# A change to a kernel

A Trainium2 kernel in raw Bass. Each change is traced through the code before it is run; then its result is given, and at the end why.

## The inputs

The reference program's inputs, by name, type and shape:

~~~text
x: float32 [6250, 64]
src: int32 [206250]
dst: int32 [206250]
edge_type_8: int32 [206250]
edge_weight: float32 [206250]
L0_gnn_conv_W: float32 [4, 64, 64]
L0_gnn_conv_b: float32 [4, 64]
L0_gnn_att_W: float32 [4, 1, 128]
L0_gnn_conv_nw: float32 [4, 64]
L0_gnn_conv_nb: float32 [4, 64]
L0_gnn_hid_W: float32 [4, 64, 64]
L0_gnn_hid_b: float32 [4, 64]
L0_gnn_hid_nw: float32 [4, 64]
L0_gnn_hid_nb: float32 [4, 64]
L1_gnn_head_w: float32 [64]
L1_gnn_head_b: float32 [1]
L1_gnn_tail_w: float32 [64]
L1_gnn_tail_b: float32 [1]
L1_gnn_rel_w: float32 [8]
L2_gnn_W1_root: float32 [64, 64]
L2_gnn_W1_rel: float32 [64, 64]
L2_gnn_b1: float32 [64]
L2_gnn_W2_root: float32 [64, 64]
L2_gnn_W2_rel: float32 [64, 64]
L2_gnn_b2: float32 [64]
~~~

## The kernel

This version passes the check below. Parts that the changes do not touch are left out, as marked.

~~~python
from contextlib import ExitStack
import concourse.bass as bass
from concourse import mybir
F32 = mybir.dt.float32
BF16 = mybir.dt.bfloat16
U8 = mybir.dt.uint8
FP8 = mybir.dt.float8e4
I32 = mybir.dt.int32
U16 = mybir.dt.uint16
ALU = mybir.AluOpType
ACT = mybir.ActivationFunctionType
AX = mybir.AxisListType.X
P = 128
N = 6250
# ... lines 15 to 20 left out
TF = 1620
EP = P * TF
LAYERS = 4
NTYPES = 8
CH = 27
NCH = TF // CH
OR = 4
PB = 9
NBK = CH // PB
TC = 108
LO = 112
H1 = 7
# ... lines 33 to 38 stand in the diff
NREC = EP // KC
KCOL = -(-NREC // P)
NRB = 74
NDB = NRB // 2
UC = 8
GU = KC // UC
HC = 2 * UC
HS = P // HC
PART = 4
EVERY = PART // 4
# ... lines 49 to 51 left out
PHASES = [(1, 5), (5, 10), (10, NCH // OR)]
# ... lines 53 to 68 left out
assert NRB * P == E // KC + N and NDB % 2 == 1 and TF % CH == 0 and TF % TC == 0 and NCH % OR == 0
def gnn(nc, x_in, src, dst, etype, eweight, conv_W, conv_b, att_W, conv_nw, conv_nb, hid_W, hid_b, hid_nw, hid_nb,
        head_w, head_b, tail_w, tail_b, rel_w, W1_root, W1_rel, b1, W2_root, W2_rel, b2, out):
    with ExitStack() as ctx:
        def sb(name, shape, dt=F32):
            return ctx.enter_context(nc.sbuf_tensor(name, shape, dt))
        def sem(name):
            return ctx.enter_context(nc.semaphore(name))
# ... lines 77 to 82 left out
        digit_rows = dram("digit_rows", (3, TF, P), U8)
        onehots = dram("onehots", (NCH, P, CH * P), U8)
# ... lines 85 to 88 left out
        rel_d = dram("rel_d", (P, TF))
# ... lines 90 to 101 left out
        cont = space[:, 22600:24220]
# ... lines 103 to 122 left out
        lastc = sb("lastc", [P, 1])
        row_a = sb("row_a", [1, P])
        row_b = sb("row_b", [1, P + 1])
        rowc = sb("rowc", [1, 4, P])
        nextc = sb("nextc", [P, 1])
        carry = sb("carry", [P, 1])
# ... lines 129 to 154 left out
        VF = V[:, :, :].rearrange("p j f -> p (j f)")
        SQ = flats[:, :, :].rearrange("p a t -> p (a t)")[:, 0:NB * F].rearrange("p (j f) -> p j f", f=F)
        peF, zF = flats[:, 0, :], flats[:, 1, :]
        junk = VF[:, 1400:1400 + TF]
# ... lines 159 to 163 left out
        srcFi = view(0, TF, I32)
        dstFi = view(TF, TF, I32)
        srcF = view(2 * TF, TF)
        at = 4 * TF
# ... lines 168 to 170 left out
        digits8 = view(at, 3 * (TF // TC) * P // 4, U8).rearrange("p (k x) -> p k x", k=3); at += 3 * (TF // TC) * P // 4
        assert at <= 19360
        srcR = VF[0:TC, 0:(TF // TC) * P]
        dig = [arena[0:TC, at + i * (TF // TC) * P:at + (i + 1) * (TF // TC) * P] for i in range(3)]
        bcast = view(at + TT, OR * CH * P // 4, U8).rearrange("p (h e) -> p h e", h=OR)
        dstrows = view(0, NB * P, I32)
        assert at + TT + OR * CH * P // 4 <= 19360 and at + 3 * (TF // TC) * P <= 19360
# ... lines 178 to 209 left out
        etyI = view(3456, TF, I32)
        rel_of = view(3456 + TF, TF)
        rel_sum = view(3456 + 2 * TF, TF)
# ... lines 213 to 215 left out
        ohb = share(0, OR * CH * P // 4, U8).rearrange("p (h e) -> p h e", h=OR)
        ohr = view(0, OR * CH * P // 4, U8).rearrange("p (h e) -> p h e", h=OR)
        rowbox = share(3840, 3 * P).rearrange("p (h e) -> p h e", h=3)
        lo8 = share(6780, TF // 4, U8)
        padi = share(8400, P, I32)[0:16, :]
        signs = share(4224, TT)
        hi8 = share(6780 + TF // 4, TF // 4, U8)
        d16 = share(6780 + TF // 2, TF // 2, U16)
# ... lines 224 to 239 left out
        pb = [psum[:, i, :] for i in range(8)]
        tb = [pb[6], pb[7]]
        thirds = [psum[:, i, 0:3 * F].rearrange("p (k f) -> p f k", k=3) for i in range(2)]
        memz = sem("memz"); padz = sem("padz"); padded = sem("padded"); loaded = sem("loaded")
        consts = sem("consts"); identz = sem("identz")
        low_ready = sem("low_ready"); low_psum = sem("low_psum"); low_copied = sem("low_copied")
        low_stored = sem("low_stored")
        rows_ready = sem("rows_ready")
        w_psum = sem("w_psum")
# ... lines 249 to 255 stand in the diff
        xt_init = sem("xt_init"); heads_found = sem("heads_found"); ety_loaded = sem("ety_loaded")
        x_ready = sem("x_ready"); xt_psum = sem("xt_psum"); xt_copied = sem("xt_copied")
# ... lines 258 to 264 stand in the diff
        scan_ready = sem("scan_ready"); scan_stored = sem("scan_stored"); ends_gathered = [sem(f"ends_gathered{g}") for g in range(len(PARTS))]
# ... lines 266 to 279 stand in the diff
        w_kept = sem("w_kept"); codes_stored = sem("codes_stored"); w_stored = sem("w_stored"); w_split = sem("w_split"); w_first = sem("w_first"); w_rest = sem("w_rest"); cw_loaded = [sem("cw_loaded0"), sem("cw_loaded1")]
        hi_made = sem("hi_made"); codes_ready = sem("codes_ready"); hot_ready = sem("hot_ready")
        adj_psum = sem("adj_psum"); adj_made = sem("adj_made"); wgt_psum = sem("wgt_psum"); wgt_made = sem("wgt_made")
        mixed = sem("mixed"); rowt_ready = sem("rowt_ready"); slot_rows = sem("slot_rows"); slots_copied = sem("slots_copied")
        spot_ready = sem("spot_ready"); spotted = sem("spotted"); summed = sem("summed"); half_summed = sem("half_summed")
        adj_stored = [sem("adj_stored0"), sem("adj_stored1")]
        ones_back = sem("ones_back"); split_ready = sem("split_ready"); adj_loaded = [sem("adj_loaded0"), sem("adj_loaded1")]
        cast_act = sem("cast_act"); cast_dve = sem("cast_dve"); applied = sem("applied"); row_ready = sem("row_ready")
        place_ready = sem("place_ready"); placed = sem("placed"); merged = sem("merged")
# ... lines 289 to 297 left out
        def _(sp):
# ... lines 299 to 317 left out
            with nc.allow_non_contiguous_dma(reason="columns of a few words"):
# ... lines 319 to 332 left out
                for tile, pad in ((srcFi, src_pad), (dstFi, dst_pad)):
                    sp.dma_start(tile, pad.rearrange("(p t) -> p t", t=TF)).then_inc(loaded, 16)
                sp.dma_start(prevc[1:P, :], dst_pad.rearrange("(p t) -> p t", t=TF)[0:P - 1, TF - 1:TF]).then_inc(loaded, 16)
            with nc.allow_non_contiguous_dma(reason="the first edge of every tile"):
                sp.dma_start(base_i, dst_pad[0:TT * P].rearrange("(t e) -> t e", e=P)[:, 0:1].rearrange("t a -> a t")).then_inc(tile_row, 16)
            sp.wait_ge(keyz, 1)
            with nc.allow_non_contiguous_dma(reason="the first edge of every chunk"):
# ... lines 340 to 348 left out
            rows_of = [digit_rows[k].rearrange("(c t) e -> c (t e)", t=CH) for k in range(3)]
# ... lines 350 to 353 left out
            for h in range(OR):
                digits_in(h, slice(h, h + 1))
            sp.wait_ge(enc_ready, 3)
            for tile, full in ((lo8, lo_d), (hi8, hi_d), (d16, d16_d)):
                sp.dma_start(full.rearrange("(p t) -> p t", t=TF), tile).then_inc(enc_stored, 16)
            sp.wait_ge(next_ready, 1)
            sp.dma_start(nextc[0:P - 1, :], cont[1:P, 0:1]).then_inc(next_loaded, 16)
            sp.wait_ge(heads_zero, 1)
            sp.dma_start(heads_d.rearrange("(p t) a -> p (t a)", t=TF), zF).then_inc(heads_loaded, 16)
            with sp.Fori(1, NCH // OR) as i:
                for h in range(OR):
                    sp.wait_ge(oh_made, i * OR + (h + 1 - OR))
                    sp.sem_inc(sp_ok, 1)
                    sp.dma_start(onehots[bass.ds(i * OR + (h - OR), 1)].rearrange("a p e -> (a p) e"), ohb[:, h, :]).then_inc(oh_saved[h], 16)
                    digits_in(h, bass.ds(i * OR + h, 1))
            for h in range(OR):
                sp.wait_ge(oh_made, NCH - OR + 1 + h)
                sp.dma_start(onehots[NCH - OR + h], ohb[:, h, :]).then_inc(oh_saved[h], 16)
            sp.wait_ge(enc_stored, 48)
            sp.dma_start(rec_d[:, 0:KC], lo_d.rearrange("(c e) -> c e", e=KC)).then_inc(rec_stored, 16)
            sp.dma_start(rec_d[:, KC:2 * KC], hi_d.rearrange("(c e) -> c e", e=KC)).then_inc(rec_stored, 16)
            sp.dma_start(rec_d[:, 2 * KC:4 * KC].bitcast(U16), d16_d.rearrange("(c e) -> c e", e=KC)).then_inc(rec_stored, 16)
            def pick_loads(k):
                for h in range(OR):
                    if k == 1:
                        sp.wait_ge(oh_saved[h], 16 * (NCH // OR))
                    sp.wait_ge(pick_psum, k * NCH - (OR - 1 - h))
                    sp.dma_start(ohr[:, h, :], onehots[h]).then_inc(oh_loaded[h], 16)
                with sp.Fori(1, NCH // OR) as i:
                    for h in range(OR):
                        sp.wait_ge(pick_psum, i * OR + (k * NCH - (OR - 1 - h)))
                        sp.sem_inc(sp_ok, 1)
                        sp.dma_start(ohr[:, h, :], onehots[bass.ds(i * OR + h, 1)].rearrange("a p e -> (a p) e")).then_inc(oh_loaded[h], 16)
            def heads_in(n):
                sp.wait_ge(heads_done, ENDS_PER * (n + 1))
                sp.dma_start(zF, heads_d.rearrange("(p t) a -> p (t a)", t=TF)).then_inc(heads_loaded, 16)
            def scan_out(n, tile):
                sp.wait_ge(scan_ready, n + 1)
                sp.dma_start(scans_d.rearrange("(p t) a -> p (t a)", t=TF), tile).then_inc(scan_stored, 16)
            for k in range(LAYERS):
                if k:
                    pick_loads(k)
                heads_in(k)
                scan_out(k, zF)
                if k == 0:
                    sp.wait_ge(slot_ready, 1)
                    with nc.allow_non_contiguous_dma(reason="columns of halves of blocks"):
                        for table, halves in ((slot_rec, half_rec), (slot_dst, half_dst)):
                            for b in range(2):
                                for w in range(2):
                                    sp.dma_start(halves[KC * b:KC * b + KC, w:NRB:2], table[KC * w:KC * w + KC, b:NRB:2]).then_inc(half_moved, 16)
                if k == 1:
                    sp.wait_ge(code_read, CODES)
                    for n in range(2):
                        for which, tile in ((0, loT), (1, hiT)):
                            sp.dma_start(cw_d[n, :, :, which * P:(which + 1) * P].rearrange("d p x -> p d x"),
                                         tile.rearrange("p (d x) -> p d x", x=P)).then_inc(codes_stored, 16)
                if k == 2:
# ... lines 412 to 415 left out
                    sp.dma_start(etyI, ety_pad.rearrange("(p t) -> p t", t=TF)).then_inc(ety_loaded, 16)
                if k == 3:
                    sp.wait_ge(rel_w_ready, 1)
                    sp.dma_start(rel_d, rel_sum).then_inc(tile_saved, 16)
            whole, tail = node_dram(x_in)
            sp.wait_ge(x_ready, 2 * LAYERS + 1)
            sp.dma_start(V[:, 0:NB - 1, :], whole).then_inc(x_back, 16)
            sp.dma_start(V[0:LAST, NB - 1, :], tail).then_inc(x_back, 16)
            sp.wait_ge(x_ready, 2 * LAYERS + 2)
            sp.wait_ge(tile_saved, 16)
            sp.dma_start(relF, rel_d).then_inc(x_back, 16)
            pick_loads(LAYERS)
            heads_in(LAYERS)
            scan_out(LAYERS, peF)
            sp.wait_ge(denom_ready, 1)
            with nc.allow_non_contiguous_dma(reason="columns of halves of blocks"):
                for b in range(2):
                    for w in range(2):
                        sp.dma_start(denom[KC * w:KC * w + KC, b:NRB:2], denom_half[KC * b:KC * b + KC, w:NRB:2]).then_inc(denom_moved, 16)
            for q in range(NWT):
                sp.wait_ge(w_split, q + 1)
                lo, hi = 4 * q, min(4 * q + 4, NDB)
                sp.dma_start(cw_d[0, lo:hi, :, 2 * P:5 * P].rearrange("d p x -> p d x"),
                             w_cols[:, lo * HS:hi * HS, :, :].rearrange("p (d t) k c -> p d (t k c)", t=HS)).then_inc(w_rest if q else w_first, 16)
            def codes_in(n):
# ... lines 441 to 447 left out
            def pair(n, i, h, more=True):
                if n == 0:
                    for b in range(2):
                        sp.wait_ge(adj_made, i * (4 * GU) + (2 * h + b + 1) * GU)
                        sp.sem_inc(sp_ok, 1)
                        at = slice(4 * i + 2 * h + b, 4 * i + 2 * h + b + 1) if isinstance(i, int) else bass.ds(i * 4 + (2 * h + b), 1)
                        sp.dma_start(adj_d[at].rearrange("b p x -> (b p) x"), adj[:, b, :, :].rearrange("p a s -> p (a s)")).then_inc(adj_stored[b], 16)
                if more:
                    sp.wait_ge(hot_ready, i * (2 * HS) + (n * NDB * HS + (h + 1) * HS))
                    sp.sem_inc(sp_ok, 1)
                    at = slice(2 * i + h + 2, 2 * i + h + 3) if isinstance(i, int) else bass.ds(i * 2 + (h + 2), 1)
                    sp.dma_start(cw[:, h, :], cw_d[n, at].rearrange("d p x -> (d p) x")).then_inc(cw_loaded[h], 16)
            def pairs(n):
                with sp.Fori(0, NDB // 2 - 1) as i:
# ... lines 462 to 469 left out
            def apply_loads(n):
# ... lines 471 to 478 left out
                with sp.Fori(1, NRB // 2) as i:
                    for h in range(2):
                        sp.wait_ge(cast_act, i * 2 + (n * NRB - 1 + h))
                        sp.wait_ge(cast_dve, i * 2 + (n * NRB - 1 + h))
                        sp.sem_inc(sp_ok, 1)
                        sp.dma_start(adj8[:, h, :], adj_d[bass.ds(i * 2 + h, 1)].rearrange("b p x -> (b p) x")).then_inc(adj_loaded[h], 16)
# ... lines 485 to 490 left out
            sp.dma_start(V[:, :, :], x_d.rearrange("(j p) f -> p j f", p=P)).then_inc(x_back, 16)
# ... lines 492 to 499 left out
        def _(pool):
# ... lines 501 to 516 left out
            for j in range(NB):
                nc.gpsimd.indirect_dma_start(out=dstrows[:, j * P:(j + 1) * P], out_offset=None,
                                             in_=dst_pad.rearrange("(t e) -> t e", e=P),
                                             in_offset=bass.IndirectOffsetOnAxis(ap=starts[:, j:j + 1], axis=0)).then_inc(drows, 16)
            def scatter_heads(n):
                pool.wait_ge(spread_ready, n + 1)
                pool.wait_ge(heads_found, 1)
                pool.wait_ge(heads_loaded, 16 * (n + 1))
                for j in range(HI):
                    nc.gpsimd.indirect_dma_start(out=heads_d, out_offset=bass.IndirectOffsetOnAxis(ap=heads_at[0:LO, j:j + 1], axis=0),
                                                 in_=spread[0:LO, j:j + 1], in_offset=None).then_inc(heads_done, 16)
            def gather_ends(n, stored):
                pool.wait_ge(scan_stored, 16 * stored)
                for g, (lo, hi) in enumerate(PARTS):
                    for j in range(lo, hi):
                        nc.gpsimd.indirect_dma_start(out=gath[:, j:j + 1], out_offset=None, in_=scans_d,
                                                     in_offset=bass.IndirectOffsetOnAxis(ap=ends[:, j:j + 1], axis=0)).then_inc(ends_gathered[g], 16)
            def gather_chunks(out, table, each):
                for b in range(NRB):
                    nc.gpsimd.indirect_dma_start(out=out[:, b * each:(b + 1) * each], out_offset=None, in_=table,
                                                 in_offset=bass.IndirectOffsetOnAxis(ap=half_rec[:, b:b + 1], axis=0)).then_inc(
                                                     rec_rows if table is rec_d else weight_rows[b // 8], 16)
# ... lines 539 to 556 left out
        def _(act):
            act.wait_ge(memz, 3)
            for c in range(TF // TC):
                act.wait_ge(low_psum, c + 1)
                nc.scalar.copy(srcR[:, c * P:(c + 1) * P], tb[c % 2][0:TC, 0:P]).then_inc(low_copied, 1)
# ... lines 562 to 564 left out
            def copy_xt(e):
                for g in range(NXG):
                    n = min(4, NB - 4 * g) * P
                    act.wait_ge(xt_psum, e * NXG + g + 1)
                    nc.scalar.copy(xT[0:F, g * 512:g * 512 + n], tb[g % 2][0:F, 0:n]).then_inc(xt_copied, 1)
# ... lines 570 to 592 left out
            for k in range(LAYERS):
# ... lines 594 to 597 left out
                if k == 1:
                    act.wait_ge(rec_rows, 16 * NRB)
                    nc.scalar.copy(lo_row.rearrange("p (b e) -> p b e", e=KC), rec_lo).then_inc(lo_rows, 1)
# ... lines 601 to 612 left out
            def pair(n, i, h, unit=True, mix=True, put=True):
                D = i * 2 + (n * NDB + h)
                fixed = isinstance(i, int)
                for k in range(2 * GU):
# ... lines 617 to 630 left out
                    if put and k == 0:
                        act.wait_ge(slot_rows, D - 1)
                        if n == 0:
                            two = slice(4 * i + 2 * h - 4, 4 * i + 2 * h - 2) if fixed else bass.ds(i * 4 + (2 * h - 4), 2)
# ... lines 635 to 641 left out
            def weighted_sum(n):
                pair(n, 0, 0, mix=False, put=False)
                pair(n, 0, 1, put=False)
                with act.Fori(1, NDB // 2) as i:
# ... lines 646 to 661 left out
            for n in range(2):
# ... lines 663 to 668 left out
                with act.Fori(1, NRB // 4) as q:
# ... lines 670 to 678 left out
        def _(pe):
# ... lines 680 to 691 left out
            for c in range(TF // TC):
                if c >= 2:
                    pe.wait_ge(low_copied, c - 1)
                nc.tensor.transpose(tb[c % 2][0:TC, 0:P], srcF[:, c * TC:(c + 1) * TC], ident[:, :]).then_inc(low_psum, 1)
            pe.wait_ge(low_copied, TF // TC)
# ... lines 697 to 700 left out
            def transpose_x(e):
                pe.wait_ge(x_ready, e + 1 if e < 2 * LAYERS else e + 2)
                for g in range(NXG):
                    if e or g >= 2:
                        pe.wait_ge(xt_copied, e * NXG + g - 1)
                    for j in range(4 * g, min(4 * g + 4, NB)):
                        mm = nc.tensor.transpose(tb[g % 2][0:F, (j - 4 * g) * P:(j - 4 * g + 1) * P], X[:, j, :], ident[:, :])
# ... lines 708 to 714 left out
            def chunk_from(rows, h):
                for b in range(NBK):
                    for t in range(PB):
                        c = (b * PB + t) * P
                        for r in range(3):
                            mm = nc.tensor.matmul(pb[(h % 2) * NBK + b][:, t * HI:(t + 1) * HI], rows[:, h, c:c + P].bitcast(FP8),
                                                  table[:, r, :], start=(r == 0), stop=(r == 2))
                mm.then_inc(pick_psum, 1)
            def first_pick():
                pe.wait_ge(table_ready, 1)
                for h in range(OR):
                    pe.wait_ge(oh_made, h + 1)
                    if h >= 2:
                        pe.wait_ge(pick_read, h - 1)
                    chunk_from(ohb, h)
                for phase, (lo, hi) in enumerate(PHASES):
                    with pe.Fori(lo, hi) as i:
                        for h in range(OR):
                            pe.wait_ge(oh_made, i * OR + (h + 1))
                            pe.wait_ge(pick_read, i * OR + (h - 1))
                            pe.sem_inc(pe_ok, 1)
                            chunk_from(ohb, h)
                    if phase == 1:
                        pe.wait_ge(rp_ready, 2)
                        nc.tensor.transpose(tb[0][0:NB, 0:P], small[:, 2, :], ident[:, :]).then_inc(rp_psum, 1)
                        pe.wait_ge(rp_loaded, 32)
                        nc.tensor.transpose(tb[1][:, 0:NB], rowbox[0:NB, 1, :],
                                            ident[0:NB, 0:NB]).then_inc(en_psum, 1)
                        nc.tensor.transpose(tb[1][0:LO, P:P + HI], rowbox[0:HI, 2, 0:LO], ident[0:HI, 0:HI]).then_inc(en_psum, 1)
                        pe.wait_ge(last_ready, 1)
                        nc.tensor.transpose(tb[0][0:1, 0:P], lastc[:, :], ident[:, :]).then_inc(row_psum, 1)
                        pe.wait_ge(last_ready, 2)
                        nc.tensor.transpose(tb[0][0:1, 0:P], lastc[:, :], ident[:, :]).then_inc(row_psum, 1)
            def pick(k):
                pe.wait_ge(table_ready, k + 1)
                for h in range(OR):
# ... lines 751 to 767 stand in the diff
                        pe.wait_ge(mm_read, n * NMG + g - 5)
                    for j in range(8 * g, min(8 * g + 8, NB)):
                        o = pb[g % 6][:, (j - 8 * g) * F:(j - 8 * g + 1) * F]
                        mm = nc.tensor.matmul(o, xT[0:F + 1, j * P:(j + 1) * P], weights, start=True, stop=more is None)
                        if more is not None:
                            mm = nc.tensor.matmul(o, acc[0:F, j * P:(j + 1) * P], more, start=False, stop=True)
                    mm.then_inc(mm_psum, 1)
            def slots():
                pe.wait_ge(key_onehot, 1)
# ... lines 777 to 784 left out
            def codes():
                pe.wait_ge(lo_rows, 1)
                pe.wait_ge(hi_rows, 1)
                for g in range(CODES):
                    if g >= 4:
                        pe.wait_ge(code_read, g - 3)
                    row = lo_row if g % 2 == 0 else hi_row
                    for q in range(8 * (g // 2), min(8 * (g // 2) + 8, NDB)):
                        mm = nc.tensor.transpose(pb[g % 4].bitcast(BF16)[:, (q % 8) * P:(q % 8 + 1) * P], row[:, q * P:(q + 1) * P], ident_bf[:, :])
# ... lines 794 to 806 left out
                pe.wait_ge(wt_split, (n + 1) * NWT)
            for k in range(LAYERS):
                if k == 0:
                    pe.wait_ge(bb_copied, 4)
                transpose_x(2 * k)
                if k == 0:
                    pe.wait_ge(xt_init, 2)
                scalars(k)
                if k == 0:
# ... lines 816 to 822 stand in the diff
                if k == 1:
                    codes()
                if k == 2:
                    weights(0)
                transpose_x(2 * k + 1)
                products(k, hidT[:, k, :])
# ... lines 829 to 835 stand in the diff
                u = i * (4 * GU) + (n * NDB * 2 * GU + h * 2 * GU + k + 1)
                hot = i * (2 * HS) + (n * NDB * HS + h * HS + k // 2 + 1)
                early = k if isinstance(i, int) and n + i + h == 0 else 2
                ring = (k // 2) % 2
                if n == 0:
                    if k % 2 == 0:
                        pe.wait_ge(codes_ready, hot)
                    if early >= 1:
                        pe.wait_ge(adj_made, u - 1)
# ... lines 845 to 863 left out
            def pair(n, i, h, unit=True, mix=True, put=True):
                D = i * 2 + (n * NDB + h)
                M = F + 1 if n == 0 else F
                for k in range(2 * GU):
# ... lines 868 to 878 left out
                    if mix and k < MIXED:
                        if k == 0:
                            pe.wait_ge(wgt_made, i * (4 * GU) + (n * NDB * 2 * GU + h * 2 * GU))
                            if n or not isinstance(i, int) or 2 * i + h > 1:
# ... lines 883 to 922 left out
            def blocks(n):
# ... lines 924 to 926 left out
                with pe.Fori(1, NRB // 4) as q:
# ... lines 928 to 954 left out
        def _(dve):
            count = [0]
            def link(ins):
                count[0] += 1
                ins.then_inc(link_done, 1)
                dve.wait_ge(link_done, count[0])
# ... lines 961 to 974 left out
            link(nc.vector.tensor_copy(zF, dstFi))
            link(nc.vector.tensor_copy(prevf[:, :], prevc[:, :]))
            link(nc.vector.tensor_tensor(cont[:, 1:TF], zF[:, 1:TF], zF[:, 0:TF - 1], ALU.is_equal))
            link(nc.vector.tensor_tensor(cont[:, 0:1], zF[:, 0:1], prevf[:, :], ALU.is_equal))
# ... lines 979 to 981 left out
            nc.vector.memset(row_a[:, :], 0.0).then_inc(x_ready, 1)
            dve.wait_ge(low_copied, TF // TC)
            whole, tmp, tmq = dig
            link(nc.vector.tensor_scalar(whole, srcR, 0.25, 1.0 / LO, ALU.add, ALU.mult))
            link(nc.vector.tensor_copy(tmp.bitcast(I32), whole))
            link(nc.vector.tensor_copy(whole, tmp.bitcast(I32)))
            link(nc.vector.scalar_tensor_tensor(tmp, whole, -float(LO), srcR, ALU.mult, ALU.add))
            link(nc.vector.tensor_scalar(tmq, tmp, 0.0, None, ALU.is_lt))
            link(nc.vector.scalar_tensor_tensor(tmp, tmq, float(LO), tmp, ALU.mult, ALU.add))
# ... lines 991 to 997 left out
            nc.vector.tensor_copy(d16, zF).then_inc(enc_ready, 1)
# ... lines 999 to 1002 left out
            nc.vector.memset(zF, 0.0).then_inc(heads_zero, 1)
# ... lines 1004 to 1007 left out
            link(nc.vector.tensor_scalar(reset[:, :], cont[:, :], CAP, None, ALU.mult))
# ... lines 1009 to 1016 left out
            link(nc.vector.scalar_tensor_tensor(digit[:, :], edge_of[:, 0:1], -float(LO), iota_col[:, :], ALU.mult, ALU.add))
            link(nc.vector.scalar_tensor_tensor(digit[:, :], edge_of[:, 1:2], -float(LO + H2), digit[:, :], ALU.mult, ALU.add))
            link(nc.vector.tensor_scalar(edge_of[:, :], edge_of[:, :], BELOW, None, ALU.mult))
            for r in range(2):
                link(nc.vector.tensor_scalar(other[:, r, :], other[:, r, :], 0.0, edge_of[:, r:r + 1], ALU.not_equal, ALU.mult))
            link(nc.vector.tensor_tensor(other[:, 2, :], other[:, 0, :], other[:, 1, :], ALU.add))
            def table_of(k):
# ... lines 1024 to 1026 left out
                link(nc.vector.scalar_tensor_tensor(rest[:, 2, :], pqs[:, :, 0], is_lo[:, 0:1], other[:, 2, :], ALU.mult, ALU.add))
# ... lines 1028 to 1032 left out
            def pick_of(at, h):
                banks = psum[:, h * NBK:(h + 1) * NBK, 0:PB * HI].rearrange("p b (t a) -> p b t a", a=HI)
                nc.vector.tensor_reduce(peF[:, at].rearrange("p (b t) -> p b t", t=PB), banks, AX, ALU.max).then_inc(pick_read, 1)
            def columns(h):
                nc.vector.tensor_scalar(ohb[:, h, :], bcast[:, h, :], digit[:, 0:1], ONE_FP8, ALU.is_equal,
                                        ALU.mult).then_inc(oh_made, 1)
            def first_rows():
                dve.wait_ge(counted, NB)
                link(nc.vector.tensor_scalar(small[:, 1, :], small[:, 0, :], 0.5, TT / 2.0 - 1.0, ALU.mult, ALU.add))
# ... lines 1042 to 1044 left out
            def row_bounds():
                dve.wait_ge(drows, 16 * NB)
                for j in range(NB):
                    link(nc.vector.tensor_scalar(junk[:, 0:P], dstrows[:, j * P:(j + 1) * P], node_id[:, j:j + 1], None, ALU.is_lt,
                                                 ALU.add, accum_out=small[:, 0, j:j + 1]))
                link(nc.vector.scalar_tensor_tensor(small[:, 2, :], small[:, 1, :], float(P), small[:, 0, :], ALU.mult, ALU.add))
                link(nc.vector.tensor_scalar(small[:, 3, :], node_id[:, :], float(-N), 0.0, ALU.add, ALU.max))
                link(nc.vector.tensor_tensor(small[:, 2, :], small[:, 2, :], small[:, 3, :], ALU.add))
                nc.vector.memset(row_b[:, 0:1], 0.0).then_inc(rp_ready, 1)
                link(nc.vector.tensor_reduce(lastc[:, :], cont[:, :], AX, ALU.min))
                dve.wait_ge(rp_psum, 1)
                nc.vector.tensor_copy(rowbox[0:NB, 0, :], tb[0][0:NB, 0:P]).then_inc(rp_copied, 1)
                dve.wait_ge(en_psum, 2)
                nc.vector.tensor_copy(heads_at[0:LO, :], tb[1][0:LO, P:P + HI]).then_inc(heads_found, 1)
                link(nc.vector.tensor_scalar(small[:, 4, :], tb[1][:, 0:NB], -1.0, None, ALU.add))
                link(nc.vector.tensor_copy(ends[:, :], small[:, 4, :]))
                nc.vector.memset(row_b[:, :], 0.0).then_inc(last_ready, 1)
                dve.wait_ge(row_psum, 1)
                link(nc.vector.tensor_copy(rowc[:, 0, :], tb[0][0:1, 0:P]))
                link(nc.vector.tensor_scalar(rowc[:, 1, :], rowc[:, 0, :], CAP, None, ALU.mult))
                link(nc.vector.tensor_scalar(rowc[:, 2, :], rowc[:, 0, :], 1.0, CAP, ALU.subtract, ALU.mult))
                dve.wait_ge(next_loaded, 16)
                link(nc.vector.tensor_reduce(lastc[:, :], cont[:, 1:TF], AX, ALU.min))
                nc.vector.tensor_tensor(lastc[:, :], lastc[:, :], nextc[:, :], ALU.min).then_inc(last_ready, 1)
                dve.wait_ge(row_psum, 2)
                link(nc.vector.tensor_scalar(rowc[:, 3, :], tb[0][0:1, 0:P], 1.0, CAP, ALU.subtract, ALU.mult))
            def first_pick():
                for h in range(OR):
# ... lines 1073 to 1076 left out
                    else:
                        dve.wait_ge(pick_psum, h)
                        pick_of(slice((h - 1) * CH, h * CH), (h - 1) % 2)
                for phase, (lo, hi) in enumerate(PHASES):
                    with dve.Fori(lo, hi) as i:
                        for h in range(OR):
# ... lines 1083 to 1085 left out
                            dve.wait_ge(pick_psum, i * OR + h)
                            pick_of(bass.ds(i * (OR * CH) + (h - 1) * CH, CH), (h - 1) % 2)
# ... lines 1088 to 1091 left out
                dve.wait_ge(pick_psum, NCH)
                pick_of(slice((NCH - 1) * CH, NCH * CH), (NCH - 1) % 2)
                dve.wait_ge(pick_read, NCH)
# ... lines 1095 to 1097 left out
            def scale_rows(lo, hi):
                norm_parts[0] += 1
                total, root, fits, inv = (small[:, r, lo:hi] for r in range(4))
                nc.vector.memset(row_a[:, 0:1], 0.0).then_inc(square_me, 1)
# ... lines 1102 to 1106 left out
                link(nc.vector.tensor_scalar(total, total, 1.0 / F, EPS * DOWN, ALU.mult, ALU.add))
                link(nc.vector.tensor_tensor(total, total, inv, ALU.mult))
                link(nc.vector.tensor_tensor(total, total, inv, ALU.mult))
                link(nc.vector.tensor_scalar(total, total, -0.5, 1.5, ALU.mult, ALU.add))
                link(nc.vector.tensor_tensor(inv, inv, total, ALU.mult))
                link(nc.vector.scalar_tensor_tensor(inv, inv, DOWN ** 0.5, fits, ALU.mult, ALU.mult))
            def rmsnorm(l, which, lo, hi):
# ... lines 1114 to 1117 left out
                link(nc.vector.tensor_tensor(v, v, bc(small[:, 3, :], lo, hi), ALU.mult))
                link(nc.vector.tensor_tensor(v, v, w, ALU.mult))
                ins = nc.vector.tensor_tensor(X[:, lo:hi, :], v, b, ALU.add)
                if hi == NB:
                    ins.then_inc(x_ready, 1)
                else:
                    link(ins)
            def layernorm():
                link(nc.vector.tensor_reduce(small[:, 4, :], V[:, :, :], AX, ALU.add))
                link(nc.vector.tensor_scalar(small[:, 4, :], small[:, 4, :], 1.0 / F, None, ALU.mult))
# ... lines 1128 to 1154 stand in the diff
            def weights(n):
                def columns_of(q):
                    return slice(4 * q * P, min(4 * q + 4, NDB) * P)
                def mask(q):
                    cols = columns_of(q)
                    dve.wait_ge(weight_rows[q], 32 * (min(8 * q + 8, NRB) - 8 * q))
                    nc.vector.scalar_tensor_tensor(wrow[:, cols], hi_row[:, cols], NOROW / 2, wrow[:, cols], ALU.is_lt, ALU.mult).then_inc(wt_masked, 1)
                    dve.wait_ge(wt_masked, q + 1)
                    each = wrow[:, cols].rearrange("p (c e) -> p c e", e=KC)
                    ins = nc.vector.tensor_reduce(denom_half[:, 8 * q:min(8 * q + 8, NRB)], each, AX, ALU.add)
# ... lines 1165 to 1191 left out
            def slots():
                dve.wait_ge(key_loaded, 32)
                dve.wait_ge(enc_stored, 48)
                for h in range(OR):
                    dve.wait_ge(oh_saved[h], 16 * (NCH // OR))
# ... lines 1197 to 1219 left out
                link(nc.vector.tensor_tensor_scan(run[:, 2, :], onesc, run[:, 1, :], 0.0, ALU.mult, ALU.add))
# ... lines 1221 to 1224 left out
                dve.wait_ge(slot_psum, 1)
                link(nc.vector.tensor_tensor(slot_rel[:, :], slot_dst[:, :], pb[5][:, 384:384 + NRB], ALU.subtract))
                link(nc.vector.tensor_copy(slot_base[:, :], slot_dst[0:1, :]))
            def relations():
                dve.wait_ge(ety_loaded, 16)
                for e in range(NTYPES):
                    link(nc.vector.tensor_scalar(rel_sum if e == 0 else rel_of, etyI, float(e), relw[:, e:e + 1], ALU.is_equal, ALU.mult))
                    if 0 < e < NTYPES - 1:
                        link(nc.vector.tensor_tensor(rel_sum, rel_sum, rel_of, ALU.add))
                nc.vector.tensor_tensor(rel_sum, rel_sum, rel_of, ALU.add).then_inc(rel_w_ready, 1)
# ... lines 1235 to 1243 stand in the diff
                dve.wait_ge(exp_ready, k + 1)
                link(nc.vector.scalar_tensor_tensor(peF, peF, TINY, peF, ALU.is_ge, ALU.mult))
                scan(2 * k + 1, zF, peF, reset[:, :], rowc[:, 1, :], ALU.min, ALU.add, 0.0).then_inc(scan_ready, 1)
                if k == 0:
                    slots()
                if k == 1:
                    dve.wait_ge(rec_rows, 16 * NRB)
                    dve.wait_ge(half_moved, 128)
                    hi3 = hi_row.rearrange("p (b e) -> p b e", e=KC)
                    link(nc.vector.tensor_tensor(hi3, rec_dst, half_dst[:, :].unsqueeze(2).to_broadcast([P, NRB, KC]), ALU.not_equal))
                    nc.vector.scalar_tensor_tensor(hi3, hi3, NOROW, rec_hi, ALU.mult, ALU.add).then_inc(hi_rows, 1)
# ... lines 1255 to 1258 left out
                for g, (lo, hi) in enumerate(PARTS):
# ... lines 1260 to 1264 left out
                    link(nc.vector.scalar_tensor_tensor(r, n, SATURATED, r, ALU.is_lt, ALU.mult))
                    link(nc.vector.tensor_tensor(v, x, bc(small[:, 5, :], lo, hi), ALU.mult))
# ... lines 1267 to 1269 left out
                for g in range(NMG):
                    lo, hi = 8 * g, min(8 * g + 8, NB)
                    dve.wait_ge(mm_psum, k * NMG + g + 1)
                    ins = nc.vector.scalar_tensor_tensor(V[:, lo:hi, :], pb[g % 6][:, 0:(hi - lo) * F].rearrange("p (j f) -> p j f", f=F),
                                                         0.0, X[:, lo:hi, :], ALU.max, ALU.add)
                    ins.then_inc(mm_read, 1)
                dve.wait_ge(mm_read, (k + 1) * NMG)
                rmsnorm(k, 2, 0, NB)
            dve.wait_ge(x_back, 32)
# ... lines 1279 to 1285 stand in the diff
            link(nc.vector.tensor_scalar(reset[:, :], cont[:, :], 1.0, CAP, ALU.subtract, ALU.mult))
            link(scan(2 * LAYERS + 1, zF, peF, reset[:, :], rowc[:, 2, :], ALU.add, ALU.max, -CAP))
            link(nc.vector.tensor_scalar(reset[:, 0:TF - 1], cont[:, 1:TF], 1.0, CAP, ALU.subtract, ALU.mult))
            link(nc.vector.tensor_scalar(reset[:, TF - 1:TF], nextc[:, :], 1.0, CAP, ALU.subtract, ALU.mult))
            link(scan(2 * LAYERS + 2, reset[:, :], peF, reset[:, :], rowc[:, 3, :], ALU.add, ALU.max, -CAP, back=1))
            link(nc.vector.tensor_tensor(zF, zF, reset[:, :], ALU.max))
            link(nc.vector.tensor_tensor(peF, peF, zF, ALU.subtract))
            nc.vector.tensor_scalar(peF, peF, 0.0, None, ALU.min).then_inc(logit_ready, 1)
            dve.wait_ge(exp_ready, LAYERS + 1)
            nc.vector.memset(row_a[:, :], 0.0).then_inc(scan_ready, 1)
# ... lines 1296 to 1299 left out
            def onehots_of_step(n, i, h, t):
# ... lines 1301 to 1308 left out
                if not (isinstance(i, int) and n + i + h == 0 and t < 2):
# ... lines 1310 to 1315 left out
                nc.vector.tensor_tensor(ohw[:, ring, :, :, :, :], each, three, ALU.mult).then_inc(hot_ready, 1)
            def pair(n, i, h, bases, unit=True, mix=True, put=True):
                D = i * 2 + (n * NDB + h)
                for t in range(HS):
                    if unit:
                        onehots_of_step(n, i, h, t)
                    if put and t == 2:
                        dve.wait_ge(spotted, D - 1)
                        M = F + 1 if n == 0 else F
                        for b in range(2):
                            win = acc[0:M, bass.ds(bases[2 * h + b], P)]
# ... lines 1327 to 1332 left out
                    if mix and t == 5:
                        for b in range(2):
                            block = bass.ds(i * 4 + (2 * h - 2 + b), 1) if not isinstance(i, int) else slice(4 * i + 2 * h - 2 + b, 4 * i + 2 * h - 1 + b)
                            ins = nc.vector.tensor_scalar(spot[:, 1 - h, b, :], iota_row[:, :], slot_rel[:, block], None, ALU.is_equal)
                        ins.then_inc(spot_ready, 1)
            def bases_of(i, count=4):
                return nc.values_load_multi_w_load_instructions(slot_base[0:1, bass.ds(i * 4 - 4, count)], engines=[mybir.EngineType.DVE],
                                                                min_val=0, max_val=N - 1)[1]
            def weighted_sum(n):
# ... lines 1342 to 1344 left out
                with dve.Fori(1, NDB // 2) as i:
# ... lines 1346 to 1355 left out
            def from_acc(n, scale):
                M = F + 1 if scale else F
                for g in range(NB // 7):
# ... lines 1359 to 1361 left out
                    if scale:
                        link(nc.vector.tensor_scalar(small[:, 5, lo:hi], p[:, :, F], LEAST, None, ALU.max))
                        link(nc.vector.reciprocal(small[:, 5, lo:hi], small[:, 5, lo:hi]))
                        nc.vector.tensor_tensor(V[:, lo:hi, :], p[:, :, 0:F], bc(small[:, 5, :], lo, hi), ALU.mult).then_inc(at_read, 1)
# ... lines 1366 to 1372 left out
            def block_step(n, q, r, before, load=True, row=True):
                if row and (before >= 2 or n):
# ... lines 1375 to 1378 left out
                if row and before >= 2:
# ... lines 1380 to 1382 left out
                if load:
                    if before >= 4 or n:
                        dve.wait_ge(placed, q * 4 + (n * NRB + r - 3))
                    nc.vector.tensor_scalar(place[:, r, :], iota_row[:, :], slot_rel[:, bass.ds(q * 4 + r, 1)], None,
                                            ALU.is_equal).then_inc(place_ready, 1)
                if before >= 3:
                    o = (r - 3) % 4
                    first = nc.vector.value_load(slot_base[0:1, bass.ds(q * 4 + (r - 3), 1)], min_val=0, max_val=N - 1)
                    dve.wait_ge(placed, q * 4 + (n * NRB + r - 2))
                    win = acc[0:F, bass.ds(first, WIN)]
                    nc.vector.tensor_tensor(win, pb[2 + o][0:F, 0:P], win, ALU.add).then_inc(merged, 1)
                    dve.wait_ge(merged, q * 4 + (n * NRB + r - 2))
            def blocks(n):
# ... lines 1396 to 1406 left out
                with dve.Fori(1, NRB // 4) as q:
                    for r in range(4):
                        block_step(n, q, r, 4)
                for r in range(5):
                    block_step(n, NRB // 4, r, 4, load=r < 2, row=r < 4)
                dve.wait_ge(merged, (n + 1) * NRB)
            for u in (1, 2):
                blocks(u - 1)
                if u == 2:
                    dve.wait_ge(x_back, 64)
# ... lines 1417 to 1425 left out
                if u == 1:
                    nc.vector.memset(row_a[:, :], 0.0).then_inc(x_ready, 1)
# ... lines 1428 to 1451 left out
~~~

## The check

Each version is built for the chip and then run in the instruction-level simulator with its race detector on. The run must end, and the outputs must be finite and agree with the reference within bounds. A version can fail by a data race, a semaphore race, a deadlock, NaN or inf, wrong values, a read of memory that it has not written, or a refusal by the build. The simulator fills memory that was never written with NaN and refuses most reads of bytes that still belong to an earlier tile. The race detector takes semaphore waits and drains, with what follows from them, as order. Queue order serves between TensorE's matmuls and transposes, except in the row-tile case below; on another engine it does not order a compute instruction's write after an earlier compute instruction's read, whatever the distance. It also counts as data races, when nothing orders them, two engines on one PSUM bank and 32-partition quadrant, reads included; two matmuls from different row tiles of one tiling mode into one bank and quadrant; and two Pool instructions in which different Q7 cores both read or both write the same 16 partitions, the cores being counted from each operand's start partition. A wait on an engine's compute instruction covers its earlier compute instructions. Most reads of SBUF or PSUM bytes last written under another tensor's name are refused, padding included.

## Change 1, to the kernel above

~~~diff
--- before.py
+++ after.py
@@ -33,6 +33,7 @@
 H2 = 8
 HI = H1 * H2
 BELOW = -2.0 ** 126
+MID = 36
 WIN = P
 KC = 64
 NCHUNK = TT * P // KC
@@ -249,7 +250,7 @@
         bb_psum = sem("bb_psum"); bb_copied = sem("bb_copied")
         tile_row = sem("tile_row"); drows = sem("drows"); rp_ready = sem("rp_ready"); rp_psum = sem("rp_psum")
         rp_copied = sem("rp_copied"); rp_stored = sem("rp_stored"); rp_loaded = sem("rp_loaded")
-        en_psum = sem("en_psum"); idx_ready_n = sem("idx_ready_n")
+        en_psum = sem("en_psum")
         tile_saved = sem("tile_saved")
         bc_loaded = [sem(f"bc_loaded{h}") for h in range(OR)]
         oh_made = sem("oh_made"); oh_saved = [sem(f"oh_saved{h}") for h in range(OR)]
@@ -258,7 +259,7 @@
         pq_psum = sem("pq_psum"); table_ready = sem("table_ready"); spread_ready = sem("spread_ready")
         heads_done = sem("heads_done"); heads_loaded = sem("heads_loaded"); heads_zero = sem("heads_zero")
         oh_loaded = [sem(f"oh_loaded{h}") for h in range(OR)]
-        pick_psum = sem("pick_psum"); pick_read = sem("pick_read"); pick_mul = sem("pick_mul")
+        pick_psum = sem("pick_psum"); pick_read = sem("pick_read")
         last_ready = sem("last_ready"); row_psum = sem("row_psum"); crow_ready = sem("crow_ready")
         col_psum = sem("col_psum")
         logit_ready = sem("logit_ready"); exp_ready = sem("exp_ready")
@@ -266,14 +267,14 @@
         var_ready = sem("var_ready"); std_ready = sem("std_ready")
         mm_psum = sem("mm_psum"); mm_read = sem("mm_read")
         x_stored = sem("x_stored")
-        rel_w_ready = sem("rel_w_ready"); x_back = sem("x_back"); dve_ok = sem("dve_ok")
+        rel_w_ready = sem("rel_w_ready"); x_back = sem("x_back")
         square_me = sem("square_me"); squared = sem("squared"); next_ready = sem("next_ready"); next_loaded = sem("next_loaded"); half_ready = sem("half_ready"); counted = sem("counted"); pe_ok = sem("pe_ok"); sp_ok = sem("sp_ok"); digits_ready = sem("digits_ready")
         out_stored = sem("out_stored"); link_done = sem("link_done")
         at_psum = sem("at_psum"); at_read = sem("at_read")
         enc_ready = sem("enc_ready"); enc_stored = sem("enc_stored"); rec_stored = sem("rec_stored")
         keyz = sem("keyz"); key_loaded = sem("key_loaded"); key_onehot = sem("key_onehot"); key_psum = sem("key_psum")
         key_present = sem("key_present"); run_psum = sem("run_psum"); slot_ready = sem("slot_ready"); slot_psum = sem("slot_psum")
-        rec_ready = sem("rec_ready"); rec_rows = sem("rec_rows"); lo_rows = sem("lo_rows"); hi_rows = sem("hi_rows")
+        rec_rows = sem("rec_rows"); lo_rows = sem("lo_rows"); hi_rows = sem("hi_rows")
         code_psum = sem("code_psum"); code_read = sem("code_read")
         half_moved = sem("half_moved"); weight_rows = [sem(f"weight_rows{q}") for q in range(NWT)]; wt_psum = sem("wt_psum"); wt_split = sem("wt_split")
         wt_masked = sem("wt_masked"); denom_ready = sem("denom_ready"); denom_moved = sem("denom_moved"); denom_put = sem("denom_put")
@@ -751,17 +752,33 @@
                     pe.wait_ge(oh_loaded[h], 16 * ((k - 1) * (NCH // OR) + 1))
                     pe.wait_ge(pick_read, k * NCH - 1 + h)
                     chunk_from(ohr, h)
-                with pe.Fori(1, NCH // OR) as i:
+                def next_chunk(i, h):
+                    pe.wait_ge(oh_loaded[h], i * 16 + 16 * ((k - 1) * (NCH // OR) + 1))
+                    pe.wait_ge(pick_read, i * OR + (k * NCH - 1 + h))
+                    if not isinstance(i, int):
+                        pe.sem_inc(pe_ok, 1)
+                    chunk_from(ohr, h)
+                with pe.Fori(1, MID // OR) as i:
                     for h in range(OR):
-                        pe.wait_ge(oh_loaded[h], i * 16 + 16 * ((k - 1) * (NCH // OR) + 1))
-                        pe.wait_ge(pick_read, i * OR + (k * NCH - 1 + h))
-                        pe.sem_inc(pe_ok, 1)
-                        chunk_from(ohr, h)
-            def carries(n, back=0):
+                        next_chunk(i, h)
+                for h in range(2):
+                    next_chunk(MID // OR, h)
+                carry_row(2 * k)
+                for h in range(2, OR):
+                    next_chunk(MID // OR, h)
+                carry_column(2 * k)
+                with pe.Fori(MID // OR + 1, NCH // OR) as i:
+                    for h in range(OR):
+                        next_chunk(i, h)
+            def carry_row(n):
                 pe.wait_ge(last_ready, n + 3)
                 nc.tensor.transpose(tb[0][0:1, 0:P], lastc[:, :], ident[:, :]).then_inc(row_psum, 1)
+            def carry_column(n, back=0):
                 pe.wait_ge(crow_ready, n + 1)
                 nc.tensor.transpose(tb[1][:, 0:1], row_b[0:1, back:P + back], ident[0:1, 0:1]).then_inc(col_psum, 1)
+            def carries(n, back=0):
+                carry_row(n)
+                carry_column(n, back)
             def products(n, weights, more=None):
                 for g in range(NMG):
                     if g >= 6:
@@ -816,7 +833,8 @@
                     first_pick()
                 else:
                     pick(k)
-                carries(2 * k)
+                if k == 0:
+                    carries(0)
                 carries(2 * k + 1)
                 if k == 0:
                     slots()
@@ -829,7 +847,7 @@
             transpose_x(2 * LAYERS)
             scalars(LAYERS)
             pick(LAYERS)
-            for n in range(3):
+            for n in range(1, 3):
                 carries(2 * LAYERS + n, back=int(n == 2))
             weights(1)
             def products_of_unit(n, i, h, k):
@@ -1128,27 +1146,43 @@
                 link(nc.vector.tensor_tensor(V[:, :, :], V[:, :, :], bc(small[:, 4, :], 0, NB), ALU.subtract))
                 scale_rows(0, NB)
                 nc.vector.tensor_tensor(X[:, :, :], V[:, :, :], bc(small[:, 3, :], 0, NB), ALU.mult).then_inc(x_ready, 1)
+            def way(a, back):
+                return a[:, ::-1] if back else a
+            def scan_rows(data, factors, op0, op1, first, back=0):
+                link(nc.vector.tensor_tensor_scan(junk, way(factors, back), way(data, back), first, op0, op1))
+                nc.vector.tensor_copy(lastc[:, :], junk[:, TF - 1:TF]).then_inc(last_ready, 1)
+            def scan_carries(n, row, op0, op1, first, back=0):
+                dve.wait_ge(row_psum, n + 3)
+                link(nc.vector.tensor_copy(row_a[:, :], tb[0][0:1, 0:P]))
+                link(nc.vector.memset(row_b[:, P:P + 1] if back else row_b[:, 0:1], first))
+                nc.vector.tensor_tensor_scan(way(row_b[:, 1 - back:P + 1 - back], back), way(row, back), way(row_a[:, :], back), first, op0,
+                                             op1).then_inc(crow_ready, 1)
+            def scan_on(n, tile, data, factors, op0, op1, back=0):
+                dve.wait_ge(col_psum, n + 1)
+                link(nc.vector.tensor_copy(carry[:, :], tb[1][:, 0:1]))
+                return nc.vector.tensor_tensor_scan(way(tile, back), way(factors, back), way(data, back), carry[:, 0:1], op0, op1)
+            def scan(n, tile, data, factors, row, op0, op1, first, back=0):
+                scan_rows(data, factors, op0, op1, first, back)
+                scan_carries(n, row, op0, op1, first, back)
+                return scan_on(n, tile, data, factors, op0, op1, back)
             def pick(k):
                 table_of(k)
                 base = k * NCH
-                with dve.Fori(0, NCH // 2) as i:
+                def two_picks(i):
                     for h in range(2):
                         dve.wait_ge(pick_psum, i * 2 + (base + h + 1))
-                        pick_of(bass.ds(i * (2 * CH) + h * CH, CH), h)
+                        pick_of(slice((2 * i + h) * CH, (2 * i + h + 1) * CH) if isinstance(i, int) else bass.ds(i * (2 * CH) + h * CH, CH), h)
+                with dve.Fori(0, MID // 2) as i:
+                    two_picks(i)
+                dve.wait_ge(heads_loaded, 16 * (k + 2))
+                scan_rows(zF, cont[:, :], ALU.mult, ALU.add, 0.0)
+                two_picks(MID // 2)
+                scan_carries(2 * k, rowc[:, 0, :], ALU.mult, ALU.add, 0.0)
+                two_picks(MID // 2 + 1)
+                link(scan_on(2 * k, zF, zF, cont[:, :], ALU.mult, ALU.add))
+                with dve.Fori(MID // 2 + 2, NCH // 2) as i:
+                    two_picks(i)
                 dve.wait_ge(pick_read, base + NCH)
-            def scan(n, tile, data, factors, row, op0, op1, first, back=0):
-                def way(a):
-                    return a[:, ::-1] if back else a
-                link(nc.vector.tensor_tensor_scan(junk, way(factors), way(data), first, op0, op1))
-                nc.vector.tensor_copy(lastc[:, :], junk[:, TF - 1:TF]).then_inc(last_ready, 1)
-                dve.wait_ge(row_psum, n + 3)
-                link(nc.vector.tensor_copy(row_a[:, :], tb[0][0:1, 0:P]))
-                link(nc.vector.memset(row_b[:, P:P + 1] if back else row_b[:, 0:1], first))
-                nc.vector.tensor_tensor_scan(way(row_b[:, 1 - back:P + 1 - back]), way(row), way(row_a[:, :]), first, op0,
-                                             op1).then_inc(crow_ready, 1)
-                dve.wait_ge(col_psum, n + 1)
-                link(nc.vector.tensor_copy(carry[:, :], tb[1][:, 0:1]))
-                return nc.vector.tensor_tensor_scan(way(tile), way(factors), way(data), carry[:, 0:1], op0, op1)
             def spread_heads(n, event):
                 dve.wait_ge(heads_loaded, 16 * (event + 2))
                 link(scan(n, zF, zF, cont[:, :], rowc[:, 0, :], ALU.mult, ALU.add, 0.0))
@@ -1235,9 +1269,9 @@
             for k in range(LAYERS):
                 if k == 0:
                     first_pick()
+                    spread_heads(0, 0)
                 else:
                     pick(k)
-                spread_heads(2 * k, k)
                 link(nc.vector.tensor_tensor(peF, peF, zF, ALU.add))
                 link(nc.vector.scalar_tensor_tensor(peF, peF, 0.2, peF, ALU.mult, ALU.max))
                 nc.vector.tensor_scalar(peF, peF, TOP, None, ALU.min).then_inc(logit_ready, 1)
@@ -1279,7 +1313,6 @@
             link(nc.vector.tensor_tensor(V[:, :, :], V[:, :, :], X[:, :, :], ALU.add))
             layernorm()
             pick(LAYERS)
-            spread_heads(2 * LAYERS, LAYERS)
             dve.wait_ge(x_back, 48)
             link(nc.vector.tensor_tensor(peF, peF, zF, ALU.add))
             link(nc.vector.tensor_tensor(peF, peF, relF, ALU.add))
~~~

### Trace

1. The hunks in the diff's order.
   - `MID = 36` is added.
   - The semaphores `idx_ready_n`, `pick_mul`, `dve_ok` and `rec_ready` are dropped.
   - In the PE's `pick(k)`, the single loop is split at chunk 36. `carry_row(2 * k)` (PSUM bank 6, `lastc`, `last_ready`, `row_psum`) goes in after two chunks, and `carry_column(2 * k)` (bank 7, `row_b`, `crow_ready`, `col_psum`) after four.
   - `carries` is rebuilt from those two halves. The PE layer loop calls `carries(0)` only for k = 0, and the final loop starts at n = 1.
   - On DVE, `scan` is cut into `scan_rows`, `scan_carries` and `scan_on`. `pick(k)` holds them between chunk reads and now waits on `heads_loaded`.
   - The calls to `spread_heads` for k > 0 and for `LAYERS` are removed.
   - The SP and Pool code is untouched.

2. Constants. TF = 1620 and CH = 27 give NCH = 60. OR = 4 gives NCH // OR = 15. MID // OR = 9, and MID // 2 = 18. PB = 9 gives NBK = 3, so `chunk_from` writes `pb[(h % 2) * NBK + b]`, banks 0 to 5. `tb = [pb[6], pb[7]]` stands apart, so the inserted transposes share no bank with the chunks.

3. Does the PE issue every chunk once?
   - The opening four calls give chunks 0 to 3, and `pe.Fori(1, 9)` gives 4 to 35.
   - `next_chunk(9, 0)` and `next_chunk(9, 1)` give 36 and 37, then 38 and 39 follow.
   - `pe.Fori(10, 15)` gives 40 to 59, which makes 60 in all.
   - Chunk c waits for `pick_read` >= 60k - 1 + c, the read of chunk c - 2. That read frees its three banks. The count is the same as before the change.

4. Does DVE read every chunk once? `Fori(0, 18)` reads 0 to 35, `two_picks(18)` reads 36 and 37, `two_picks(19)` reads 38 and 39, and `Fori(20, 30)` reads 40 to 59. With an int i, the slice for i = 18, h = 0 is columns 972 to 998. That is 36 * 27 onwards, and it matches the dynamic form.

5. Do the PE and DVE agree on the carries, leaving SP aside? Take k = 1, n = 2.
   - DVE reads chunk 35, runs `scan_rows` and raises `last_ready`.
   - The PE issues 36 and 37, which need only reads 34 and 35, then waits for `last_ready` >= 5.
   - It transposes and raises `row_psum`. DVE, after reading 36 and 37, waits for `row_psum` >= 5.
   - The PE issues 38 and 39, whose reads of 36 and 37 are already done. DVE's `crow_ready` lets `carry_column` run, and `scan_on` then has its `col_psum`.
   - Between these two engines there is no cycle.
   - Counts for k = 0: `first_pick` covers two `last_ready` events, and scan n needs n + 3. `carries(0)` with `spread_heads(0, 0)` supplies n = 0. Then `carries(1)` pairs with the second scan. For later k, the row and column for 2k come in `pick` and those for 2k + 1 in `carries(2 * k + 1)`. At the end, n = 8 comes from `pick(4)`, with 9 and 10 from `range(1, 3)`. The counts agree.

6. The moved wait is `dve.wait_ge(heads_loaded, 16 * (k + 2))`. Who raises it, and when?
   - The first printed increment is the SP store of zeros into `heads_d`, which gives 16.
   - Each `heads_in(n)` adds 16 with `sp.dma_start(zF, heads_d...)`.
   - After `heads_in(0)` the value is 32. The value 48 that k = 1 asks for therefore comes from `heads_in(1)`.
   - Pool's `scatter_heads(n)` waits on 16 * (n + 1), which fits the same sequence.

7. Where does `heads_in(1)` stand in SP's stream? The printed loop is `if k: pick_loads(k)`, then `heads_in(k)`, then `scan_out(k, zF)`. SP must therefore get through all of `pick_loads(1)` before it issues the load of zF. The diff does not touch this loop.

8. What does `pick_loads(1)` need? Its loop has `sp.wait_ge(pick_psum, i * OR + (k * NCH - (OR - 1 - h)))`.
   - First trip, i = 1, h = 0: 4 + 60 - 3 = 61, so chunk 0 of this layer has been issued and completed. The PE gets there freely.
   - Middle trip, i = 9, h = 0: 36 + 60 - 3 = 93, so 33 chunks are done. This is reached.
   - Last trip, i = 14, h = 3: 56 + 60 = 116, so 56 chunks of this layer are done.

9. Can the PE complete 56 chunks while DVE waits at the new place?
   - DVE has read 36 chunks and stands at `heads_loaded` >= 48. It has not run `scan_rows`, so `last_ready` remains 4.
   - The PE issues chunks 36 and 37. Their `oh_loaded` values come from SP loads that need only 93 and 94.
   - It then stops in `carry_row(2)` at `pe.wait_ge(last_ready, 5)`. `pick_psum` is 60 + 38 = 98.
   - SP goes on with i = 9, h = 3 (96), i = 10, h = 0 (97) and i = 10, h = 1 (98). At i = 10, h = 2 it needs 40 + 60 - 1 = 99, which never comes.

10. The cycle closes. SP waits for `pick_psum` 99 from the PE, the PE waits for `last_ready` 5 from DVE, and DVE waits for `heads_loaded` 48 from SP's later `heads_in(1)`. Could the PE pass without its carry? Even with no `carry_row`, chunk 38 needs `pick_read` 60 - 1 + 38 = 97, the read of chunk 36, which DVE performs only after its wait. Nothing in the cycle depends on timing. Each engine's stream meets its waits in program order.

11. Could an omitted line raise `heads_loaded` or issue the load elsewhere? The printed `heads_in` and its call are complete. An additional early increment would let the reads of zF run ahead of this load. The old wait of 16 * (event + 2) counts exactly these events. No printed line offers another producer.

12. Remaining places, briefly.
    - `way(a, back)` keeps the old slicing, and `row_b[:, 1 - back:P + 1 - back]` is unchanged.
    - `scan_rows` writes `junk` in V columns 1400 to 3019. The picks write peF and read PSUM, so they are disjoint from it.
    - `carry`, `row_a` and `row_b` copies remain linked. `lastc` is rewritten only after `row_psum` waits of earlier scans.
    - The dropped semaphores appear in no printed use. Omitted lines cannot be checked.
    - Layer 0 keeps the old order, because `first_pick` is unchanged and `spread_heads(0, 0)` follows it.

13. Weighing. Layer 0 should run through as before. In layer 1 the three-engine cycle of step 10 is met on every schedule, before any altered value could reach an output. No race was found ahead of it. The forecast is a deadlock, with SP at `pick_psum` 99, the PE at `last_ready` 5 and DVE at `heads_loaded` 48.

Verdict before the run: it deadlocks (chance of passing: 3 in 100).

### Result

The version deadlocked.

~~~text
DeadlockException: Deadlock detected!
simulate(): machine quiescent with 30 timeline(s) still parked — deadlock:
  core 0 I-1582: parked on SemWait { wait: SyncWait { sync_type: semaphore, id: 157, ant_name: Some("scan_stored"), wait_mode: sem_ge_imm, wait_value: Some(32), wait_reg: None }, receive_overhead_ns: 8 }
  core 0 I-266: parked on SemWait { wait: SyncWait { sync_type: semaphore, id: 148, ant_name: Some("pick_psum"), wait_mode: sem_ge_reg, wait_value: None, wait_reg: Some("SP_tmp_263") }, receive_overhead_ns: 0 }
  core 0 I-3234: parked on SemWait { wait: SyncWait { sync_type: semaphore, id: 154, ant_name: Some("logit_ready"), wait_mode: sem_ge_imm, wait_value: Some(2), wait_reg: None }, receive_overhead_ns: 8 }
[cut]
~~~

## Trying a fix

Step 10 found this cycle. I-266, the register wait on `pick_psum`, is SP inside `pick_loads(1)`; its value is not printed. I-1582, waiting for `scan_stored` 32, and I-3234, waiting for `logit_ready` 2, are downstream. The message is cut before `heads_loaded` or `last_ready` could appear.

~~~diff
--- before.py
+++ after.py
@@ -381,4 +381,5 @@
                     sp.wait_ge(pick_psum, k * NCH - (OR - 1 - h))
                     sp.dma_start(ohr[:, h, :], onehots[h]).then_inc(oh_loaded[h], 16)
+                heads_in(k)
                 with sp.Fori(1, NCH // OR) as i:
                     for h in range(OR):
@@ -395,5 +396,6 @@
                 if k:
                     pick_loads(k)
-                heads_in(k)
+                else:
+                    heads_in(k)
                 scan_out(k, zF)
                 if k == 0:
@@ -427,5 +429,4 @@
             sp.dma_start(relF, rel_d).then_inc(x_back, 16)
             pick_loads(LAYERS)
-            heads_in(LAYERS)
             scan_out(LAYERS, peF)
             sp.wait_ge(denom_ready, 1)
~~~

`heads_in(k)` now precedes the loop whose waits need chunks past 38, so `heads_loaded` 48 no longer depends on DVE's carry; `LAYERS` gets the same cure. Each load is still issued once. The new risk is the earlier write of zF, which `SQ` overlaps: the left-out `spread_ready` increment likely follows the last such use. Pool's place before each scatter is also hidden, but its parked gather suggests that `scatter_heads(1)` was passed. Chance of passing: 84 in 100.

The patched version passed the check.

The run confirms that issuing the heads load earlier ends the deadlock, at `LAYERS` too; the patched version was not run on a chip. The change's carries stay between picks. The patch orders more than needed: SP's loads of chunks 4 to 59 now wait for `heads_done`, so their overlap with Pool's scatter is given up. By the code, a loop split after trip i = 8 would likely serve. The forecast guessed at left-out lines for `spread_ready` and Pool's order.

## Why change 1 failed

The deciding rule comes from the code: a wait needs a producer that does not itself depend on what the waiter does only after that wait. The Trainium skill's page "Debugging Trainium Hangs" lists unsatisfiable semaphore waits as a cause of hangs, so a chip would hang too. In the kernel before the change, DVE read all 60 chunks before `spread_heads` waited for the heads.

The trace in hindsight. The forecast of a deadlock was right, and steps 6 to 10 decided it; their counts hold on a recount. Step 11 rested partly on left-out SP lines, where another `heads_loaded` increment could have stood; the deadlock speaks against one in time. Step 12 left the unseen uses of dropped semaphores open; the build reached simulation, which settles that names resolve, and the pass of the patched version bears out step 13's finding that no race stood ahead of the cycle.

To carry over. When a wait on a load is moved earlier in an engine's stream, as here into the middle of a loop shared by several engines, check that the issuing engine reaches that load with only the progress that the waiting engine makes before the wait. Compare the last count that the issuer needs before the load with what the other engines can still supply.
